# A change to a kernel

A Trainium2 kernel in Tile for eight cores. Each change is traced through the code before it is run; then its result is given, and at the end why.

## The inputs

From the reference program:

~~~python
kernel_name = 'mk_seq_postln_d1_jaxref_r8_4a5c0c'
_drawn_inputs = setup_float32
def setup_float32(seed: int=0):
    np.random.seed(seed)
    _w = jnp.asarray
    def _L0_attn_setup():
        import jax, jax.numpy as jnp
        import numpy as np
        B, T, C, NF = (8, 256, 128, 64)
        EPS = 1e-06
        def mmnorm(x):
            return x / (jnp.max(jnp.abs(x), axis=-1, keepdims=True) + EPS)
        def _scanner(y, x, freq_W, freq_b, out_W, out_b):
            z = jnp.concatenate([y, x], axis=-1)
            f = z @ freq_W + freq_b
            z = jnp.concatenate([jnp.sin(f), jnp.cos(f)], -1) @ out_W + out_b
            return mmnorm(z)
        key = jax.random.key(0)
        ks = jax.random.split(key, 8)
        def w(k, shape, fan_in):
            return jax.random.normal(k, shape, jnp.float32) * (1.0 / np.sqrt(fan_in))
        return {'x': jax.random.normal(ks[0], (B, T, C), jnp.float32), 'attn_W': w(ks[1], (C, 2 * C), C), 'attn_b': jnp.zeros((2 * C,), jnp.float32), 'freq_W': w(ks[2], (2 * C, NF), 2 * C), 'freq_b': jnp.zeros((NF,), jnp.float32), 'out_W': w(ks[3], (2 * NF, C), 2 * NF), 'out_b': jnp.zeros((C,), jnp.float32), 'proj_W': w(ks[4], (C, C), C), 'proj_b': jnp.zeros((C,), jnp.float32), 'identity': jax.random.uniform(ks[5], (C,), jnp.float32)}
    _L0_attn_in = _L0_attn_setup()
    def _L0_ffn_setup():
        import jax, jax.numpy as jnp
        import numpy as np
        TOP_K = 2
        key = jax.random.key(0)
        k1, k2, k3, k4 = jax.random.split(key, 4)
        B, S, H, I, E = (2, 256, 128, 512, 8)
        return {'hidden_states': jax.random.normal(k1, (B, S, H), jnp.float32), 'gate_w': jax.random.normal(k2, (E, H), jnp.float32) * 0.02, 'gate_up_proj': jax.random.normal(k3, (E, 2 * I, H), jnp.float32) * 0.02, 'down_proj': jax.random.normal(k4, (E, H, I), jnp.float32) * 0.02}
    _L0_ffn_in = _L0_ffn_setup()
    _d = {'L0_attn_x': _L0_attn_in['x'], 'L0_attn_attn_W': _L0_attn_in['attn_W'], 'L0_attn_attn_b': _L0_attn_in['attn_b'], 'L0_attn_freq_W': _L0_attn_in['freq_W'], 'L0_attn_freq_b': _L0_attn_in['freq_b'], 'L0_attn_out_W': _L0_attn_in['out_W'], 'L0_attn_out_b': _L0_attn_in['out_b'], 'L0_attn_proj_W': _L0_attn_in['proj_W'], 'L0_attn_proj_b': _L0_attn_in['proj_b'], 'L0_attn_identity': _L0_attn_in['identity'], 'L0_ffn_gate_w': _L0_ffn_in['gate_w'], 'L0_ffn_gate_up_proj': _L0_ffn_in['gate_up_proj'], 'L0_ffn_down_proj': _L0_ffn_in['down_proj']}
    _x0 = _d['L0_attn_x']
    _d['L0_attn_x'] = jax.random.normal(jax.random.fold_in(jax.random.key(0), 1), (8, 512, 128), dtype=_x0.dtype)
    del _x0
    return _d
def setup_float32(seed=0):
    import zlib
    import numpy as np
    out = dict(_drawn_inputs(seed))
    spreads = {'L0_attn_attn_b': (0.0, 0.1),
     'L0_attn_freq_b': (0.0, 0.1),
     'L0_attn_out_b': (0.0, 0.1),
     'L0_attn_proj_b': (0.0, 0.1)}
    factors = {'L0_ffn_gate_w': 7.786, 'L0_ffn_gate_up_proj': 6.804, 'L0_ffn_down_proj': 6.815}
    for name, (base, spread) in spreads.items():
        noise = np.random.default_rng([zlib.crc32(name.encode()), seed]).standard_normal(out[name].shape)
        drawn = base * np.exp(spread * noise) if base else spread * noise
        out[name] = jnp.asarray(drawn.astype(out[name].dtype))
    for name, factor in factors.items():
        out[name] = (out[name] * factor).astype(out[name].dtype)
    return out
def setup_inputs():
    return {k: jnp.asarray(v).astype(jnp.bfloat16) for k, v in setup_float32(0).items()}
~~~

## The kernel

This version passes the check below. Parts that the changes do not touch are left out, as marked.

~~~python
import math
from contextlib import ExitStack
import concourse.bass as bass
import concourse.tile as tile
from concourse import masks, mybir
from concourse.libnrt import (
    PhysicalAddress,
    get_dma_mask_from_physical,
    logical_to_physical_core_id,
)
A = mybir.AluOpType
F = mybir.ActivationFunctionType
DT = mybir.dt
X = mybir.AxisListType.X
INV2PI = 1.0 / (2.0 * math.pi)
TWO_PI = 6.2831845
MAGIC = 12582912.0
SHIFT = 192.0
EPS_MM = 1e-6
EPS_LN = 1e-5
C = 128
T = 512
NCH = 4
# ... lines 24 to 31 stand in the diff
    def add(self, eng, occ, prio, fn, r=(), w=(), alloc=None, lag=0, post=0):
        o = dict(eng=eng, occ=occ, prio=prio, fn=fn, deps=set(), alloc=[alloc] if alloc else [], i=len(self.ops),
                 toks=set(r) | set(w), lag=lag, post=post, start=None)
        for t in r:
            if t in self.writer:
                o["deps"].add(self.writer[t])
        for t in w:
            if t in self.writer:
                o["deps"].add(self.writer[t])
            o["deps"].update(self.readers.get(t, ()))
        for t in r:
            self.readers.setdefault(t, []).append(o["i"])
        for t in w:
            self.writer[t] = o["i"]
            self.readers[t] = []
        o["deps"].discard(o["i"])
# ... lines 48 to 54 stand in the diff
            for t in o["toks"]:
                users.setdefault(t, []).append(o["i"])
        held = {p: [] for p in self.bufs}
        free = {}
        todo = list(self.ops)
        order = []
        while todo:
            best = None
            for o in todo:
# ... lines 64 to 78 left out
                key = (t + o["lag"], o["prio"], o["i"])
# ... lines 80 to 89 left out
        order.sort(key=lambda o: (o["start"], o["i"]))
# ... lines 91 to 101 left out
def kernel(tc, ins, outs):
    nc = tc.nc
    f32, f16, bf16 = DT.float32, DT.float16, DT.bfloat16
    out = outs[0]
    x_d = ins["L0_attn_x"]
    PE = nc.tensor
    with (
        ExitStack() as stack,
        tc.sbuf_pool(name="cst", bufs=1) as cst,
        tc.sbuf_pool(name="stp", bufs=2) as stp,
        tc.sbuf_pool(name="ffn", bufs=6) as fp,
        tc.psum_pool(name="pA", bufs=3) as pA,
# ... lines 114 to 261 stand in the diff
            return t[key]
        def sb(key, shape, dtype=f32, tag=None, pool=None):
# ... lines 264 to 269 stand in the diff
                if g < 2:
                    PE.transpose(ps[:, j, :], gup_n[:, g, j * C : (j + 1) * C], idb[:])
                else:
                    PE.matmul(
                        ps[:, j, :], dn_n[:].rearrange("p (i j) -> p j i", j=4)[:, j, :], jc[:],
                        start=(j == 0), stop=True, skip_group_check=True,
                    )
        def w_act(g, h):
            nc.scalar.copy(
# ... lines 279 to 281 left out
        def share_w():
            for arm in tc.SwitchCoreId([mybir.EngineType.Pool], n=256):
# ... lines 284 to 286 left out
                for r in range(8):
                    ph = phys(arm, r)
                    pa = PhysicalAddress.from_phys(ph, node_id=arm.node_id_4)
                    d = bass.Dst(wT[:, rank], rid=pa.rid, pnc=pa.pnc, write_sem=wsem.sem)
                    mk = get_dma_mask_from_physical(me, ph) if r != rank else 0xFFFF
                    if mk == 0xFFFF:
                        near.append(d)
                    else:
                        far.append(d)
                        fmask |= mk
                cc.remote_dma_fused(
                    [
                        bass.RemoteDMATransfer(dma_engine_mask=fmask, src=bass.Src(wmine[:]), dsts=far),
                        bass.RemoteDMATransfer(dma_engine_mask=0xFFFF & ~fmask, src=bass.Src(wmine[:]), dsts=near),
                    ]
# ... lines 302 to 311 stand in the diff
        def x_pe(h):
            xp = psum(("xp", h), "C", [P, 2, C])
            for c in range(2):
                PE.matmul(xp[:, c], xT[:, (2 * h + c) * P : (2 * h + c + 1) * P], jc[:], start=(c == 0), stop=False, skip_group_check=True)
                PE.matmul(xp[:, c], pbm[:], jc[:], start=False, stop=True, skip_group_check=True)
        pbm = cst.tile([P, P], f16, name="pbm")
        pbf = cst.tile([P, 1], f32, name="pbf")
        pWT = cst.tile([P, C], f16, name="pWT")
        pWc = cst.tile([P, C], f16, name="pWc")
        def pbm_dve():
            nc.vector.tensor_copy(out=pbf[:], in_=pbc[:])
            nc.vector.tensor_scalar(out=pbm[:], in0=id16[:], scalar1=0.0, scalar2=pbf[:], op0=A.mult, op1=A.add)
        def p1_pe():
            PE.transpose(psum(("p1",), "C", [P, C], bf16)[:], pW[:], idb[:])
        def p2_pe():
            PE.matmul(psum(("p2",), "C", [P, C])[:], pWT[:], jc[:], start=True, stop=True)
# ... lines 328 to 347 stand in the diff
        steps = [1, 2, 4, 8, 16, 32, 64, 128, 256]
        ua = lambda k, i: t["u", k, i][:, 0].rearrange("p h f -> p (h f)")
        ub = lambda k, i: t["u", k, i][:, 1].rearrange("p h f -> p (h f)")
        rot = lambda k, i: t["dg", k, i]
        def f_bias(k, c, n):
            f = psum(("f", k, c), "B", [P, P])
            w = min(n, P)
            rhs = fones[:, P - w : 2 * P - w] if c * P < n else fones[:, P : 2 * P]
            PE.matmul(f[:], fblf, rhs, start=True, stop=False, skip_group_check=True)
        def f_mm(k, c, lo, hi, lhsT, rhs):
            PE.matmul(t["f", k, c][:, lo:hi], lhsT(), rhs(), start=False, stop=False, skip_group_check=True)
        def f_sub(k, c):
            neg = nid16 if k == 0 else nidb
            PE.matmul(t["f", k, c][:], neg[:], t["kk", k, c][:], start=False, stop=True, skip_group_check=True)
        def round_f(k, c):
            if k == 0:
                kk = sb(("kk", k, c), [P, P], f16, f"kf{c}", stp)
# ... lines 365 to 368 left out
                nc.scalar.copy(out=sb(("kk", k, c), [P, P], bf16, f"kk{c}", stp)[:], in_=t["f", k, c][:])
        def a_sin(k, c):
            sc = sb(("sc", k, c), [P, P], f16, f"sc{c}", stp)
            nc.scalar.activation(sc[:], t["f", k, c][:], F.Sin, scale=TWO_PI)
        def z_bias(k, c, w):
            zu = psum(("zu", k, c), "A", [P, 256])
            PE.matmul(zu[:, 0:w], one0[:], brow[:, 0:w], start=True, stop=False, skip_group_check=True)
        def z_mm(k, c, w):
            PE.matmul(t["zu", k, c][:, 0:w], t["sc", k, c][:], rzu[:, 0:w], start=False, stop=True, skip_group_check=True)
# ... lines 378 to 387 left out
        def a_u(k, c):
            u = sb(("u", k, c), [P, 2, 2, 64], f16, f"u{c}", stp)
            uin = t["zu", k, c][:, C:256].rearrange("p (a f) -> p a f", a=2).unsqueeze(2).broadcast_to([P, 2, 2, 64])
            nc.scalar.copy(out=u[:], in_=uin)
        def d_dg(k, c):
            dg = sb(("dg", k, c), [P, P], f16, f"dg{c}", stp)
            nc.vector.tensor_scalar(out=dg[:], in0=id16[:], scalar1=t["r", k, c][:], scalar2=None, op0=A.mult)
        O = dict(fb=14, fm=-5, kk=-24, K=-6, sin=8, zb=-25, z=0, max=20, me=29, r=1, u=-13, dg=-24)
        G = dict(fb=0, zb=100, max=60, u=150, dg=30)
        for k, n in enumerate(steps):
            last = k == len(steps) - 1
# ... lines 399 to 411 stand in the diff
                    if n < P:
                        if c > 0:
                            mms.append((0, n, lambda j=j, c=c: ua(j, c - 1), lambda j=j, c=c, n=n: rot(j, c - 1)[:, P - n : P], src(c - 1)))
                        mms.append((n, P, lambda j=j, c=c: ua(j, c), lambda j=j, c=c, n=n: rot(j, c)[:, 0 : P - n], src(c)))
                    elif c >= n // P:
                        i = c - n // P
                        mms.append((0, P, lambda j=j, i=i: ua(j, i), lambda j=j, i=i: rot(j, i)[:], src(i)))
                    mms.append((0, P, lambda j=j, c=c: ub(j, c), lambda j=j, c=c: rot(j, c)[:], src(c)))
                for lo, hi, l, r_, rd in mms:
                    S.add("pe", MM(hi - lo), pr + O["fm"], lambda k=k, c=c, a=(lo, hi, l, r_): f_mm(k, c, *a), r=rd, w=[f])
                if k == 0:
# ... lines 423 to 434 stand in the diff
                if not last:
                    S.add("act", 264, pr + O["u"], lambda k=k, c=c: a_u(k, c), r=[zu, ("m", k, c)], w=[("u", k, c)], lag=G["u"])
# ... lines 437 to 448 stand in the diff
            nc.vector.tensor_scalar(out=dst, in0=src, scalar1=t[("rs",) + key][:], scalar2=None, op0=A.mult)
        def zT_bias(c):
            PE.matmul(psum(("zT", c), "B", [P, P])[:], brow[:, 0:C], one0[:], start=True, stop=False)
        def zT_mm(c):
            PE.matmul(t["zT", c][:], rzu[:, 0:C], t["sc", L, c][:], start=False, stop=True)
        def d_y(c):
            nc.vector.tensor_tensor(
                out=sb(("yT", c), [P, P], f16)[:], in0=t["zT", c][:], in1=vT[:, c * P : (c + 1) * P], op=A.mult
            )
        def h_mm(c):
# ... lines 459 to 482 stand in the diff
            PE.matmul(lx[:, 0:E], tv, gwT[:], start=True, stop=True, skip_group_check=True)
# ... lines 484 to 518 stand in the diff
            ps = psum(("gu"[s], h, e, jj), "AB"[s], [P, 2, HT])
            for j2 in range(2):
                PE.matmul(ps[:, j2, :], wT[:, e, s * 4 + jj * 2 + j2, :], x1T[:, tk], start=(j2 == 0), stop=True, skip_group_check=True)
        def a_silu(h, e, jj):
            nc.scalar.activation(sb(("s", h, e, jj), [P, 2, HT], bf16)[:], t["g", h, e, jj][:], F.Silu)
        def d_hh(h, e, jj):
            nc.vector.tensor_tensor(
                out=sb(("hh", h, e, jj), [P, 2, HT], bf16)[:], in0=t["u", h, e, jj][:], in1=t["s", h, e, jj][:], op=A.mult
            )
        def down(h, e, jj):
            if jj == 0:
                psum(("y", h, e), "C", [P, 2, C])
            y, hh = t["y", h, e], t["hh", h, e, jj]
            for j2 in range(2):
                for b in range(2):
                    PE.matmul(
                        y[:, b], hh[:, j2].rearrange("k (p b) -> k b p", b=2)[:, b, :],
                        wT[:, e, 8 + jj * 2 + j2, :],
                        start=(jj == 0 and j2 == 0 and b == 0), stop=(jj == 1 and j2 == 1), skip_group_check=True,
                    )
# ... lines 539 to 550 stand in the diff
                rank = arm.logical % 8
                root = phys(arm, 0)
                pa = PhysicalAddress.from_phys(root, node_id=arm.node_id_4)
                if rank == 0:
                    total = sum(
                        bin(get_dma_mask_from_physical(phys(arm, r), root)).count("1") for r in range(1, 8)
                    )
                    cc.wait_inc(hsem[h], total, acquire=[recv[h][:]])
                else:
                    cc.remote_dma(
                        recv[h][:, rank - 1], o_sb[h][:], remote_sem=hsem[h], pid=pa.pnc, routing_id=pa.rid,
# ... lines 562 to 566 left out
        for h in range(2):
            for e in range(E):
                for jj in range(2):
# ... lines 570 to 574 left out
                    S.add("dve", 602, pr, lambda a=(h, e, jj): d_hh(*a), r=[("u", h, e, jj), ("s", h, e, jj)], w=[("hh", h, e, jj)], post=50, alloc=("hh", ("hh", h, e, jj)))
                    y = ("y", h, e)
                    S.add("pe", 264, pr, lambda a=(h, e, jj): down(*a), r=[("hh", h, e, jj)], w=[y], alloc=("C", y) if jj == 0 else None)
                for b in range(2):
                    acc, ce = ("acc", h, b), ("ce", h, b)
                    if b == 0 or e == E - 1:
                        S.add("dve", 263, pr, lambda a=(h, e, b): d_acc(*a), r=[y, ce], w=[acc])
                    else:
                        S.add("act", 251, pr, lambda a=(h, e, b): a_t(*a), r=[y, ce], w=[("t", h, e)])
# ... lines 584 to 592 stand in the diff
            S.issue()
~~~

## The check

Each version is built for the chip and then run in the instruction-level simulator with its race detector on. The run must end, and the outputs must be finite and agree with the reference within bounds. A version can fail by a data race, a semaphore race, a deadlock, NaN or inf, wrong values, a read of memory that it has not written, or a refusal by the build. The simulator fills memory that was never written with NaN and refuses most reads of bytes that still belong to an earlier tile. Tile gives a tile its slot at its first write; tiles of one tag take their slots in the order in which the code first writes them, while other ready work may be reordered; a deadlock over slots is found when the kernel is built. The race detector takes semaphore waits and drains, with what follows from them, as order. Queue order serves between TensorE's matmuls and transposes, except in the row-tile case below; on another engine it does not order a compute instruction's write after an earlier compute instruction's read, whatever the distance. It also counts as data races, when nothing orders them, two engines on one PSUM bank and 32-partition quadrant, reads included; two matmuls from different row tiles of one tiling mode into one bank and quadrant; and two Pool instructions in which different Q7 cores both read or both write the same 16 partitions, the cores being counted from each operand's start partition. A wait on an engine's compute instruction covers its earlier compute instructions. Most reads of SBUF or PSUM bytes last written under another tensor's name are refused, padding included.

## Change 1, to the kernel above

~~~diff
--- before.py
+++ after.py
@@ -24,8 +24,8 @@
 E = 8
 P = 128
 class Order:
-    POST = {"pe": 196, "dve": 150, "act": 190, "pool": 75}
-    SELF = {"pe": 0, "dve": 125, "act": 150, "pool": 75}
+    POST = {"pe": 196, "dve": 150, "act": 165, "pool": 75}
+    SELF = {"pe": 0, "dve": 127, "act": 150, "pool": 75}
     def __init__(self, bufs):
         self.ops, self.bufs = [], bufs
         self.writer, self.readers = {}, {}
@@ -48,7 +48,7 @@
         self.ops.append(o)
     def end(self, d, eng):
         d = self.ops[d]
-        return d["start"] + d["occ"] + (self.SELF if d["eng"] == eng else self.POST)[d["eng"]] + d["post"]
+        return d["start"] + d["occ"] + (self.SELF if d["eng"] == eng else self.POST).get(d["eng"], 0) + d["post"]
     def run(self):
         users = {}
         for o in self.ops:
@@ -114,148 +114,41 @@
         tc.psum_pool(name="pB", bufs=3) as pB,
         tc.psum_pool(name="pC", bufs=2) as pC,
     ):
-        ACT, SP = mybir.EngineType.Activation, mybir.EngineType.SP
+        S = Order({"A": 3, "B": 3, "C": 2, "s": 6, "hh": 6})
+        t = {}
+        def load(eng, key, dst, src, arrival):
+            eng.dma_start(out=dst, in_=src)
+            S.add("dma_" + key, arrival, 0, lambda: None, w=[("in", key)])
         x_tok = cst.tile([P, NCH, C], bf16, name="x_tok")
         xv = x_d[0].rearrange("(c p) d -> p c d", p=P)
-        nc.sync.dma_start(out=x_tok[:, 0:2], in_=xv[:, 0:2])
         aW = cst.tile([P, 2 * C], bf16, name="aW")
-        nc.scalar.dma_start(out=aW[:], in_=ins["L0_attn_attn_W"][:, :])
-        nc.sync.dma_start(out=x_tok[:, 2:4], in_=xv[:, 2:4])
         oW = cst.tile([P, C], bf16, name="oW")
-        nc.scalar.dma_start(out=oW[:], in_=ins["L0_attn_out_W"][:, :])
         fW = cst.tile([P, 2, 64], bf16, name="fW")
-        nc.sync.dma_start(
-            out=fW[:], in_=ins["L0_attn_freq_W"][:, :].rearrange("(a p) f -> p a f", p=P)
+        ab = cst.tile([P, 2], bf16, name="ab")
+        zcol = cst.tile([P, 2], bf16, name="zcol")
+        fbrow = cst.tile([1, 64], bf16, name="fbrow")
+        gup_n = cst.tile([P, 2, 4 * C], bf16, name="gup_n")
+        dn_n = cst.tile([P, 4 * P], bf16, name="dn_n")
+        pW = cst.tile([P, C], bf16, name="pW")
+        pbc = cst.tile([P, 1], bf16, name="pbc")
+        gw = cst.tile([E, C], bf16, name="gw")
+        load(nc.sync, "x0", x_tok[:, 0:2], xv[:, 0:2], 2500)
+        load(nc.scalar, "aW", aW[:], ins["L0_attn_attn_W"][:, :], 2900)
+        load(nc.sync, "fW", fW[:], ins["L0_attn_freq_W"][:, :].rearrange("(a p) f -> p a f", p=P), 3100)
+        load(nc.scalar, "oW", oW[:], ins["L0_attn_out_W"][:, :], 3400)
+        load(nc.sync, "id", zcol[:, 1:2], ins["L0_attn_identity"][:].unsqueeze(1), 3500)
+        load(nc.scalar, "ab", ab[:], ins["L0_attn_attn_b"][:].rearrange("(a p) -> p a", p=P), 3800)
+        load(nc.sync, "fb", fbrow[:], ins["L0_attn_freq_b"][:].unsqueeze(0), 3900)
+        load(nc.scalar, "ob", zcol[:, 0:1], ins["L0_attn_out_b"][:].unsqueeze(1), 4200)
+        load(nc.sync, "x1", x_tok[:, 2:4], xv[:, 2:4], 4500)
+        load(
+            nc.sync, "gup", gup_n[:],
+            ins["L0_ffn_gate_up_proj"][0].rearrange("(s p j) h -> p s (j h)", s=2, p=P), 6500,
         )
-        ab = cst.tile([P, 2], bf16, name="ab")
-        nc.gpsimd.dma_start(
-            out=ab[:], in_=ins["L0_attn_attn_b"][:].rearrange("(a p) -> p a", p=P)
-        )
-        zcol = cst.tile([P, 2], bf16, name="zcol")
-        nc.gpsimd.dma_start(out=zcol[:, 0:1], in_=ins["L0_attn_out_b"][:].unsqueeze(1))
-        nc.gpsimd.dma_start(out=zcol[:, 1:2], in_=ins["L0_attn_identity"][:].unsqueeze(1))
-        fbrow = cst.tile([P, 64], bf16, name="fbrow")
-        nc.vector.memset(fbrow[:], 0.0)
-        nc.sync.dma_start(out=fbrow[0:1, :], in_=ins["L0_attn_freq_b"][:].unsqueeze(0))
-        nc.scalar.dma_start(out=fbrow[32:33, :], in_=ins["L0_attn_freq_b"][:].unsqueeze(0))
-        browb = cst.tile([1, C], bf16, name="browb")
-        nc.sync.dma_start(out=browb[:], in_=ins["L0_attn_out_b"][:].unsqueeze(0))
-        gup_n = cst.tile([P, 2, 4 * C], bf16, name="gup_n")
-        nc.sync.dma_start(
-            out=gup_n[:],
-            in_=ins["L0_ffn_gate_up_proj"][0].rearrange("(s p j) h -> p s (j h)", s=2, p=P),
-        )
-        dn_n = cst.tile([P, 4 * P], bf16, name="dn_n")
-        nc.sync.dma_start(out=dn_n[:], in_=ins["L0_ffn_down_proj"][0])
-        pW = cst.tile([P, C], bf16, name="pW")
-        nc.sync.dma_start(out=pW[:], in_=ins["L0_attn_proj_W"][:, :])
-        pbc = cst.tile([P, 1], bf16, name="pbc")
-        nc.sync.dma_start(out=pbc[:], in_=ins["L0_attn_proj_b"][:].unsqueeze(1))
-        gw = cst.tile([E, C], bf16, name="gw")
-        nc.sync.dma_start(out=gw[:], in_=ins["L0_ffn_gate_w"][:, :])
-        id16 = cst.tile([P, P], f16, name="id16")
-        masks.make_identity(nc, id16[:])
-        idb = cst.tile([P, P], bf16, name="idb")
-        nc.vector.tensor_copy(out=idb[:], in_=id16[:])
-        nid16 = cst.tile([P, P], f16, name="nid16")
-        nc.vector.tensor_scalar(
-            out=nid16[:], in0=id16[:], scalar1=-1.0, scalar2=None, op0=A.mult
-        )
-        jc = cst.tile([P, P], f16, name="jc")
-        nc.vector.tensor_scalar(
-            out=jc[:], in0=id16[:], scalar1=-1.0 / C, scalar2=None, op0=A.add
-        )
-        nidb = cst.tile([P, P], bf16, name="nidb")
-        nc.vector.tensor_copy(out=nidb[:], in_=nid16[:])
-        nhalf = cst.tile([P, 1], f32, name="nhalf")
-        nc.vector.memset(nhalf[:], -0.5)
-        warm = cst.tile([P, 1], f32, name="warm")
-        nc.scalar.activation(warm[:], nhalf[:], F.Silu)
-        one0 = cst.tile([P, P], f16, name="one0")
-        nc.vector.memset(one0[:], 0.0)
-        nc.vector.memset(one0[0:1, :], 1.0)
-        fones = cst.tile([P, 2 * P], f16, name="fones")
-        nc.vector.memset(fones[:], 0.0)
-        nc.vector.memset(fones[0:1, :], 1.0)
-        nc.vector.memset(fones[32:33, :], 1.0)
-        nc.vector.memset(fones[64:65, 0:P], 1.0)
-        nc.vector.memset(fones[96:97, :], 1.0)
-        zl = cst.tile([P, P], f16, name="zl")
-        nc.vector.memset(zl[:], 0.0)
-        brow = cst.tile([P, 256], f16, name="brow")
-        nc.vector.memset(brow[:], 0.0)
-        fbl = cst.tile([P, 2, 64], f16, name="fbl")
-        nc.vector.memset(fbl[:], 0.0)
-        recv = [cst.tile([P, E - 1, 2, C], bf16, name=f"recv{h}") for h in range(2)]
-        for h in range(2):
-            nc.gpsimd.memset(recv[h][:], 0.0)
-        wT = cst.tile([P, E, 12, P], bf16, name="wT")
-        wd = cst.tile([P, 2, 2, 64], f16, name="wd")
-        for h in range(2):
-            nc.vector.tensor_scalar(
-                out=wd[:, :, h, :], in0=fW[:], scalar1=INV2PI, scalar2=None, op0=A.mult
-            )
-        wab = cst.tile([P, 2, 64], f16, name="wab")
-        nc.vector.tensor_copy(out=wab[:], in_=wd[:, :, 0, :])
-        wabf = wab[:].rearrange("p a f -> p (a f)")
-        abf = cst.tile([P, 2], f32, name="abf")
-        nc.vector.tensor_copy(out=abf[:], in_=ab[:])
-        nc.vector.tensor_copy(out=zl[:, 0:1], in_=zcol[:, 0:1])
-        nc.vector.tensor_copy(out=zl[:, 64:65], in_=zcol[:, 1:2])
-        xT = cst.tile([P, T], bf16, name="xT")
-        qT = cst.tile([P, T], f16, name="qT")
-        for h in range(2):
-            hs = slice(h * 256, h * 256 + 256)
-            xT_ps = pC.tile([P, 256], bf16, name=f"xT_ps{h}", tag="c")
-            for c in range(2):
-                PE.transpose(xT_ps[:, c * P : (c + 1) * P], x_tok[:, h * 2 + c, :], idb[:])
-            nc.vector.tensor_copy(out=xT[:, hs], in_=xT_ps[:])
-            q_ps = pB.tile([P, 256], f32, name=f"q_ps{h}", tag="f")
-            PE.matmul(q_ps[:], aW[:, 0:C], xT[:, hs], start=True, stop=True)
-            nc.scalar.activation(qT[:, hs], q_ps[:], F.Identity, bias=abf[:, 0:1])
-        b_ps = pA.tile([P, P], f32, name="b_ps", tag="zu")
-        PE.matmul(b_ps[:], zl[:], wabf, start=True, stop=True)
-        fbf = cst.tile([P, 2, 64], f32, name="fbf")
-        for h in range(2):
-            nc.vector.tensor_scalar(
-                out=fbf[:, h, :], in0=fbrow[:], scalar1=INV2PI, scalar2=0.25 * h,
-                op0=A.mult, op1=A.add,
-            )
-        fbh = cst.tile([P, 2, 64], f16, name="fbh")
-        nc.vector.tensor_copy(out=fbh[:], in_=fbf[:])
-        nc.vector.tensor_copy(out=fbl[0:1], in_=fbh[0:1])
-        nc.vector.tensor_sub(out=fbl[32:33], in0=fbf[32:33], in1=fbh[32:33])
-        nc.vector.tensor_copy(
-            out=fbl[64:65], in_=b_ps[64:65, 0:64].unsqueeze(1).broadcast_to([1, 2, 64])
-        )
-        nc.vector.memset(fbl[96:97], SHIFT)
-        fblf = fbl[:].rearrange("p a f -> p (a f)")
-        nc.vector.tensor_copy(out=brow[0:1, 0:C], in_=browb[:])
-        nc.vector.tensor_copy(out=brow[0:1, C:256], in_=b_ps[0:1, :])
-        oWT_ps = pC.tile([P, P], bf16, name="oWT_ps", tag="c")
-        PE.transpose(oWT_ps[:], oW[:], idb[:])
-        oWT = cst.tile([P, P], f16, name="oWT")
-        nc.vector.tensor_copy(out=oWT[:], in_=oWT_ps[:])
-        rzu = cst.tile([P, 256], f16, name="rzu")
-        nc.vector.tensor_copy(out=rzu[:, 0:C], in_=oW[:])
-        m_ps = pC.tile([P, P], f32, name="m_ps", tag="c")
-        PE.matmul(m_ps[:], oWT[:], wabf, start=True, stop=True)
-        nc.vector.tensor_copy(out=rzu[:, C:256], in_=m_ps[:])
-        vT = cst.tile([P, T], f32, name="vT")
-        xpb = cst.tile([P, NCH, C], f32, name="xpb")
-        gwT = cst.tile([P, E], bf16, name="gwT")
-        wmine = cst.tile([P, 12, P], bf16, name="wmine")
-        def phys(arm, r):
-            return logical_to_physical_core_id(arm.logical - arm.logical % 8 + r, arm.node_id_4, trn_type="TRN2")
-        cc = stack.enter_context(
-            tc.collective(
-                replica_groups=[list(range(8))],
-                shared_outs=[wT[:], recv[0][:], recv[1][:]], sems=3,
-            )
-        )
-        wsem, *hsem = cc.sems
-        S = Order({"A": 3, "B": 3, "C": 2, "s": 6, "hh": 6})
-        t = {}
+        load(nc.sync, "dn", dn_n[:], ins["L0_ffn_down_proj"][0], 7500)
+        load(nc.sync, "pW", pW[:], ins["L0_attn_proj_W"][:, :], 8200)
+        load(nc.sync, "pb", pbc[:], ins["L0_attn_proj_b"][:].unsqueeze(1), 8800)
+        load(nc.sync, "gw", gw[:], ins["L0_ffn_gate_w"][:, :], 9400)
         def psum(key, pool, shape, dtype=f32):
             p, tag = {"A": (pA, "zu"), "B": (pB, "f"), "C": (pC, "c")}[pool]
             t[key] = p.tile(shape, dtype, name="_".join(map(str, key)), tag=tag)
@@ -264,6 +157,112 @@
             t[key] = (pool or fp).tile(shape, dtype, name="_".join(map(str, key)), tag=tag or str(key[0]))
             return t[key]
         MM = lambda n: n * 0.515
+        id16 = cst.tile([P, P], f16, name="id16")
+        idb = cst.tile([P, P], bf16, name="idb")
+        nid16 = cst.tile([P, P], f16, name="nid16")
+        nidb = cst.tile([P, P], bf16, name="nidb")
+        jc = cst.tile([P, P], f16, name="jc")
+        nhalf = cst.tile([P, 1], f32, name="nhalf")
+        warm = cst.tile([P, 1], f32, name="warm")
+        one0 = cst.tile([P, P], f16, name="one0")
+        fones = cst.tile([P, 2 * P], f16, name="fones")
+        zl = cst.tile([P, P], f16, name="zl")
+        brow = cst.tile([P, 256], f16, name="brow")
+        fbl = cst.tile([P, 2, 64], f16, name="fbl")
+        xr = [cst.tile([P, C + 1], f32, name=f"xr{c}") for c in range(NCH)]
+        recv = [cst.tile([P, E - 1, 2, C], bf16, name=f"recv{h}") for h in range(2)]
+        wT = cst.tile([P, E, 12, P], bf16, name="wT")
+        wd = cst.tile([P, 2, 2, 64], f16, name="wd")
+        abf = cst.tile([P, 2], f32, name="abf")
+        xT = cst.tile([P, T], bf16, name="xT")
+        qT = cst.tile([P, T], f16, name="qT")
+        fbf = cst.tile([1, 2, 64], f32, name="fbf")
+        oWT = cst.tile([P, P], f16, name="oWT")
+        rzu = cst.tile([P, 256], f16, name="rzu")
+        vT = cst.tile([P, T], f32, name="vT")
+        xpb = cst.tile([P, NCH, C], f32, name="xpb")
+        gwT = cst.tile([P, E], bf16, name="gwT")
+        wmine = cst.tile([P, 12, P], bf16, name="wmine")
+        V = nc.vector
+        def dve(occ, fn, r=(), w=(), prio=-100, **k):
+            S.add("dve", occ, prio, fn, r=r, w=w, **k)
+        with tc.manual_schedule(engines={mybir.EngineType.Pool}):
+            masks.make_identity(nc, id16[:])
+            for h in range(2):
+                nc.gpsimd.memset(recv[h][:], 0.0)
+        S.add("pool", 600, -100, lambda: None, w=[("id",)], post=100)
+        S.add("pool", 3100, -100, lambda: None, r=[("id",)], w=[("recv",)])
+        dve(10, lambda: V.memset(nhalf[:], -0.5), w=[("nhalf",)])
+        S.add("act", 1400, -100, lambda: nc.scalar.activation(warm[:], nhalf[:], F.Silu), r=[("nhalf",)])
+        dve(141, lambda: V.memset(fbl[:], 0.0), w=[("fbl0",)])
+        dve(141, lambda: V.memset(fbl[96:97], SHIFT), r=[("fbl0",)], w=[("fbl96",)])
+        dve(74, lambda: V.memset(zl[:], 0.0), w=[("zl0",)])
+        dve(141, lambda: V.memset(brow[:], 0.0), w=[("brow0",)])
+        dve(141, lambda: V.memset(fones[:], 0.0), w=[("fo0",)])
+        for i, (row, sl) in enumerate(((0, slice(0, 256)), (32, slice(0, 256)), (64, slice(0, P)), (96, slice(0, 256)))):
+            dve(200, lambda row=row, sl=sl: V.memset(fones[row : row + 1, sl], 1.0), r=[("fo0",)], w=[("fones", i)])
+        fones_r = [("fones", i) for i in range(4)]
+        dve(74, lambda: V.memset(one0[:], 0.0), w=[("o0",)])
+        dve(141, lambda: V.memset(one0[0:1, :], 1.0), r=[("o0",)], w=[("one0",)])
+        dve(102, lambda: V.tensor_copy(out=idb[:], in_=id16[:]), r=[("id",)], w=[("idb",)])
+        dve(102, lambda: V.tensor_scalar(out=nid16[:], in0=id16[:], scalar1=-1.0, scalar2=None, op0=A.mult), r=[("id",)], w=[("nid",)])
+        dve(102, lambda: V.tensor_copy(out=nidb[:], in_=nid16[:]), r=[("nid",)], w=[("nidb",)], prio=-40)
+        dve(102, lambda: V.tensor_scalar(out=jc[:], in0=id16[:], scalar1=-1.0 / C, scalar2=None, op0=A.add), r=[("id",)], w=[("jc",)], prio=-30)
+        for c in range(NCH):
+            dve(10, lambda c=c: V.memset(xr[c][:, C : C + 1], math.sqrt(EPS_LN * C)), w=[("xr1", c)], prio=-30)
+        dve(240, lambda: V.tensor_scalar(
+            out=wd[:], in0=fW[:].unsqueeze(2).broadcast_to([P, 2, 2, 64]), scalar1=INV2PI, scalar2=None, op0=A.mult),
+            r=[("in", "fW")], w=[("wd",)])
+        wabf = wd[:, :, 0, :]
+        dve(70, lambda: V.tensor_copy(out=zl[:, 64:65], in_=zcol[:, 1:2]), r=[("in", "id"), ("zl0",)], w=[("zl", 1)])
+        dve(70, lambda: V.tensor_copy(out=zl[:, 0:1], in_=zcol[:, 0:1]), r=[("in", "ob"), ("zl0",)], w=[("zl", 0)])
+        dve(70, lambda: V.tensor_copy(out=abf[:], in_=ab[:]), r=[("in", "ab")], w=[("abf",)])
+        for h in range(2):
+            dve(102, lambda h=h: V.tensor_scalar(
+                out=fbf[:, h, :], in0=fbrow[:], scalar1=INV2PI, scalar2=0.25 * h, op0=A.mult, op1=A.add),
+                r=[("in", "fb")], w=[("fbf", h)])
+        dve(135, lambda: V.tensor_copy(out=fbl[0:1], in_=fbf[:]), r=[("fbf", 0), ("fbf", 1), ("fbl0",)], w=[("fblh",)])
+        dve(202, lambda: V.tensor_sub(out=fbl[32:33], in0=fbf[:], in1=fbl[0:1]), r=[("fblh",)], w=[("fbll",)])
+        def b_pe():
+            b = psum(("b",), "A", [P, 256])
+            PE.matmul(b[:, 0:C], zl[:], wabf, start=True, stop=True, skip_group_check=True)
+            PE.matmul(b[:, C : 2 * C], zl[:], id16[:], start=False, stop=True, skip_group_check=True)
+        S.add("pe", 220, -100, b_pe, r=[("zl", 0), ("zl", 1), ("wd",), ("id",)], w=[("b",)], alloc=("A", ("b",)))
+        dve(198, lambda: V.tensor_copy(
+            out=fbl[64:65], in_=t["b",][64:65, 0:64].unsqueeze(1).broadcast_to([1, 2, 64])), r=[("b",), ("fbl0",)], w=[("fbli",)])
+        S.add("act", 158, -100, lambda: nc.scalar.copy(out=brow[0:1, 0:C], in_=t["b",][0:1, C : 2 * C]), r=[("b",), ("brow0",), ("fbli",)], w=[("brow", 0)])
+        S.add("act", 158, -100, lambda: nc.scalar.copy(out=brow[0:1, C : 2 * C], in_=t["b",][0:1, 0:C]), r=[("b",), ("brow0",), ("fbli",)], w=[("brow", 1)])
+        brow_r = [("brow", 0), ("brow", 1), ("one0",)]
+        fblf = fbl[:].rearrange("p a f -> p (a f)")
+        fbl_r = [("fblh",), ("fbll",), ("fbli",), ("fbl96",)] + fones_r
+        def xT_pe(h):
+            ps = psum(("xp_", h), "C", [P, 256], bf16)
+            for c in range(2):
+                PE.transpose(ps[:, c * P : (c + 1) * P], x_tok[:, h * 2 + c, :], idb[:])
+        def q_pe(h):
+            PE.matmul(psum(("q", h), "B", [P, 256])[:], aW[:, 0:C], xT[:, h * 256 : h * 256 + 256], start=True, stop=True)
+        for h in range(2):
+            hs = slice(h * 256, h * 256 + 256)
+            S.add("pe", 214, -100 + h, lambda h=h: xT_pe(h), r=[("in", f"x{h}"), ("idb",)], w=[("xp_", h)], alloc=("C", ("xp_", h)))
+            S.add("dve", 331, -100 + h, lambda h=h, hs=hs: V.tensor_copy(out=xT[:, hs], in_=t["xp_", h][:]), r=[("xp_", h)], w=[("xT", h)])
+            S.add("pe", 213, -100 + h, lambda h=h: q_pe(h), r=[("xT", h), ("in", "aW")], w=[("q", h)], alloc=("B", ("q", h)))
+            S.add("act", 358, -100 + h, lambda h=h, hs=hs: nc.scalar.activation(qT[:, hs], t["q", h][:], F.Identity, bias=abf[:, 0:1]),
+                  r=[("q", h), ("abf",)], w=[("qT", h)])
+        S.add("pe", 107, -80, lambda: PE.transpose(psum(("oWp",), "C", [P, P], bf16)[:], oW[:], idb[:]), r=[("in", "oW"), ("idb",)], w=[("oWp",)], alloc=("C", ("oWp",)))
+        S.add("act", 158, -80, lambda: nc.scalar.copy(out=oWT[:], in_=t["oWp",][:]), r=[("oWp",)], w=[("oWT",)])
+        dve(102, lambda: V.tensor_copy(out=rzu[:, 0:C], in_=oW[:]), r=[("in", "oW")], w=[("rzu", 0)], prio=-80)
+        S.add("pe", 107, -80, lambda: PE.matmul(psum(("mp",), "C", [P, P])[:], oWT[:], wabf, start=True, stop=True), r=[("oWT",), ("wd",)], w=[("mp",)], alloc=("C", ("mp",)))
+        S.add("act", 158, -80, lambda: nc.scalar.copy(out=rzu[:, C:256], in_=t["mp",][:]), r=[("mp",)], w=[("rzu", 1)])
+        rzu_r = [("rzu", 0), ("rzu", 1)]
+        def phys(arm, r):
+            return logical_to_physical_core_id(arm.logical - arm.logical % 8 + r, arm.node_id_4, trn_type="TRN2")
+        cc = stack.enter_context(
+            tc.collective(
+                replica_groups=[list(range(8))],
+                shared_outs=[wT[:], recv[0][:], recv[1][:]], sems=3,
+            )
+        )
+        wsem, *hsem = cc.sems
         def w_pe(g):
             ps = psum(("tw", g), "C", [P, 4, P], bf16 if g < 2 else f32)
             for j in range(4):
@@ -302,10 +301,10 @@
                 )
             cc.wait_inc(wsem, 64, acquire=[wT[:]])
         for g in range(3):
-            S.add("pe", 264, 12, lambda g=g: w_pe(g), w=[("tw", g)], alloc=("C", ("tw", g)), lag=200)
+            S.add("pe", 264, 12, lambda g=g: w_pe(g), r=[("in", "gup" if g < 2 else "dn"), ("idb",), ("jc",)], w=[("tw", g)], alloc=("C", ("tw", g)), lag=200)
             for h in range(2):
                 S.add("act", 264, 12, lambda g=g, h=h: w_act(g, h), r=[("tw", g)], w=[("wm", g, h)], lag=100)
-        S.add("pool", 400, 12, share_w, r=[("wm", g, h) for g in range(3) for h in range(2)], w=[("wT",)], post=6000)
+        S.add("pool", 400, 12, share_w, r=[("recv",)] + [("wm", g, h) for g in range(3) for h in range(2)], w=[("wT",)], post=6000)
         def v_pe(h):
             v_ps = psum(("v_ps", h), "C", [P, 256])
             PE.matmul(v_ps[:], aW[:, C : 2 * C], xT[:, h * 256 : h * 256 + 256], start=True, stop=True)
@@ -328,20 +327,20 @@
         def g_pe():
             PE.transpose(psum(("gwp",), "C", [P, E], bf16)[:], gw[:], idb[0:E, 0:E])
         for h in range(2):
-            S.add("pe", 132, 30, lambda h=h: v_pe(h), w=[("v_ps", h)], alloc=("C", ("v_ps", h)), lag=200)
+            S.add("pe", 132, 30, lambda h=h: v_pe(h), r=[("xT", h), ("in", "aW")], w=[("v_ps", h)], alloc=("C", ("v_ps", h)), lag=200)
             S.add("act", 358, 30, lambda h=h: nc.scalar.activation(
                 vT[:, h * 256 : h * 256 + 256], t["v_ps", h][:], F.Identity, bias=abf[:, 1:2]),
                 r=[("v_ps", h)], w=[("vT", h)], lag=100)
-        S.add("dve", 260, 31, pbm_dve, w=[("pbm",)], lag=100)
+        S.add("dve", 260, 31, pbm_dve, r=[("in", "pb"), ("id",)], w=[("pbm",)], lag=100)
         for h in range(2):
-            S.add("pe", 264, 40, lambda h=h: x_pe(h), r=[("pbm",)], w=[("xp", h)], alloc=("C", ("xp", h)), lag=200)
+            S.add("pe", 264, 40, lambda h=h: x_pe(h), r=[("pbm",), ("xT", h), ("jc",)], w=[("xp", h)], alloc=("C", ("xp", h)), lag=200)
             S.add("act", 264, 40, lambda h=h: nc.scalar.copy(out=xpb[:, h * 2 : h * 2 + 2], in_=t["xp", h][:]),
                 r=[("xp", h)], w=[("xpb", h)], lag=100)
-        S.add("pe", 66, 50, p1_pe, w=[("p1",)], alloc=("C", ("p1",)), lag=200)
+        S.add("pe", 66, 50, p1_pe, r=[("in", "pW"), ("idb",)], w=[("p1",)], alloc=("C", ("p1",)), lag=200)
         S.add("act", 158, 50, lambda: nc.scalar.copy(out=pWT[:], in_=t["p1",][:]), r=[("p1",)], w=[("pWT",)], lag=100)
-        S.add("pe", 66, 50, p2_pe, r=[("pWT",)], w=[("p2",)], alloc=("C", ("p2",)), lag=200)
+        S.add("pe", 66, 50, p2_pe, r=[("pWT",), ("jc",)], w=[("p2",)], alloc=("C", ("p2",)), lag=200)
         S.add("act", 158, 50, lambda: nc.scalar.copy(out=pWc[:], in_=t["p2",][:]), r=[("p2",)], w=[("pWc",)], lag=100)
-        S.add("pe", 66, 55, g_pe, w=[("gwp",)], alloc=("C", ("gwp",)), lag=200)
+        S.add("pe", 66, 55, g_pe, r=[("in", "gw"), ("idb",)], w=[("gwp",)], alloc=("C", ("gwp",)), lag=200)
         S.add("act", 90, 55, lambda: nc.scalar.copy(out=gwT[:], in_=t["gwp",][:]), r=[("gwp",)], w=[("gwT",)], lag=100)
         wa2 = wd[:, 0].rearrange("p h f -> p (h f)")
         wb2 = wd[:, 1].rearrange("p h f -> p (h f)")
@@ -399,13 +398,13 @@
             for c in range(NCH):
                 pr = 3 * k + c
                 f = ("f", k, c)
-                S.add("pe", 66, pr + O["fb"], lambda k=k, c=c, n=n: f_bias(k, c, n), w=[f], alloc=("B", f), lag=G["fb"])
+                S.add("pe", 66, pr + O["fb"], lambda k=k, c=c, n=n: f_bias(k, c, n), r=fbl_r, w=[f], alloc=("B", f), lag=G["fb"])
                 mms = []
                 cs = lambda i: slice(i * P, (i + 1) * P)
                 if k == 0:
                     lo = 1 if c == 0 else 0
-                    mms.append((0, P, lambda: wb2, lambda c=c: qT[:, cs(c)], []))
-                    mms.append((lo, P, lambda: wa2, lambda c=c, lo=lo: qT[:, c * P + lo - 1 : c * P + P - 1], []))
+                    mms.append((0, P, lambda: wb2, lambda c=c: qT[:, cs(c)], [("qT", c // 2), ("wd",)]))
+                    mms.append((lo, P, lambda: wa2, lambda c=c, lo=lo: qT[:, c * P + lo - 1 : c * P + P - 1], [("qT", c // 2), ("qT", max(c - 1, 0) // 2), ("wd",)]))
                 else:
                     j = k - 1
                     src = lambda i: [("u", j, i), ("dg", j, i)]
@@ -423,12 +422,12 @@
                     S.add("dve", 198, pr + O["kk"], lambda k=k, c=c: round_f(k, c), r=[f], w=[("kk", k, c)], post=50)
                 else:
                     S.add("act", 158, pr + O["kk"], lambda k=k, c=c: round_f(k, c), r=[f], w=[("kk", k, c)])
-                S.add("pe", 66, pr + O["K"], lambda k=k, c=c: f_sub(k, c), r=[("kk", k, c)], w=[f])
+                S.add("pe", 66, pr + O["K"], lambda k=k, c=c: f_sub(k, c), r=[("kk", k, c), ("nid",), ("nidb",)], w=[f])
                 S.add("act", 158, pr + O["sin"], lambda k=k, c=c: a_sin(k, c), r=[f], w=[("sc", k, c)])
                 w = C if last else 256
                 zu = ("zu", k, c)
-                S.add("pe", MM(w), pr + O["zb"], lambda k=k, c=c, w=w: z_bias(k, c, w), w=[zu], alloc=("A", zu), lag=G["zb"])
-                S.add("pe", MM(w), pr + O["z"], lambda k=k, c=c, w=w: z_mm(k, c, w), r=[("sc", k, c)], w=[zu])
+                S.add("pe", MM(w), pr + O["zb"], lambda k=k, c=c, w=w: z_bias(k, c, w), r=brow_r, w=[zu], alloc=("A", zu), lag=G["zb"])
+                S.add("pe", MM(w), pr + O["z"], lambda k=k, c=c, w=w: z_mm(k, c, w), r=[("sc", k, c)] + rzu_r, w=[zu])
                 S.add("dve", 198, pr + O["max"], lambda k=k, c=c: d_max(k, c), r=[zu], w=[("m", k, c)], lag=G["max"])
                 S.add("dve", 69, pr + O["me"], lambda k=k, c=c: d_me(k, c), r=[("m", k, c)], w=[("me", k, c)])
                 S.add("dve", 75, pr + O["r"], lambda k=k, c=c: d_r(k, c), r=[("me", k, c)], w=[("r", k, c)])
@@ -437,12 +436,10 @@
                     S.add("dve", 163, pr + O["dg"], lambda k=k, c=c: d_dg(k, c), r=[("r", k, c)], w=[("dg", k, c)], lag=G["dg"])
         L = len(steps) - 1
         x1T = cst.tile([P, T], f16, name="x1T")
-        def d_sq(key, src):
+        def a_sq(key, src):
             v = sb(("ve",) + key, [P, 1], f32, "ve")
-            j = sb(("jk",) + key, [P, C], f32, "jk")
-            nc.vector.tensor_tensor_reduce(
-                out=j[:], in0=src, in1=src, scale=1.0 / C, scalar=EPS_LN, op0=A.mult, op1=A.add, accum_out=v[:]
-            )
+            j = sb(("jk",) + key, [P, C + 1], bf16, "jk")
+            nc.scalar.activation(j[:], src, F.Square, scale=1.0 / math.sqrt(C), accum_out=v[:])
         def g_pow(key):
             nc.gpsimd.tensor_tensor(sb(("rs",) + key, [P, 1], f32, "rs")[:], t[("ve",) + key][:], nhalf[:], A.pow)
         def d_scale(key, dst, src):
@@ -459,24 +456,24 @@
             PE.matmul(psum(("h", c), "A", [P, C])[:], t["yT", c][:], pWc[:], start=True, stop=True)
         def d_xr(c):
             nc.vector.scalar_tensor_tensor(
-                out=sb(("xr", c), [P, C])[:], in0=t["h", c][:], scalar=t["r", L, c][:], in1=xpb[:, c],
+                out=xr[c][:, 0:C], in0=t["h", c][:], scalar=t["r", L, c][:], in1=xpb[:, c],
                 op0=A.mult, op1=A.add,
             )
         def x_T(c):
-            PE.transpose(psum(("xt", c), "C", [P, P], f16)[:], t["x1", c][:], id16[:])
+            PE.transpose(psum(("xt", c), "A", [P, P], f16)[:], t["x1", c][:], id16[:])
         for c in range(NCH):
             pr = 100 + c
-            S.add("pe", 66, pr, lambda c=c: zT_bias(c), w=[("zT", c)], alloc=("B", ("zT", c)), lag=60)
+            S.add("pe", 66, pr, lambda c=c: zT_bias(c), r=brow_r + [("kk", L, c)], w=[("zT", c)], alloc=("B", ("zT", c)), lag=60)
             S.add("pe", 66, pr, lambda c=c: zT_mm(c), r=[("sc", L, c)], w=[("zT", c)])
             S.add("dve", 202, pr, lambda c=c: d_y(c), r=[("zT", c), ("vT", c // 2)], w=[("yT", c)], post=50)
             S.add("pe", 66, pr, lambda c=c: h_mm(c), r=[("yT", c), ("pWc",)], w=[("h", c)], alloc=("A", ("h", c)))
             S.add("dve", 263, pr, lambda c=c: d_xr(c), r=[("h", c), ("r", L, c), ("xpb", c // 2)], w=[("xr", c)])
-            S.add("dve", 200, pr, lambda c=c: d_sq(("a", c), t["xr", c][:]), r=[("xr", c)], w=[("ve", c)])
+            S.add("act", 320, pr, lambda c=c: a_sq(("a", c), xr[c][:]), r=[("xr", c), ("xr1", c)], w=[("ve", c)])
             S.add("pool", 505, pr, lambda c=c: g_pow(("a", c)), r=[("ve", c)], w=[("rs", c)])
-            S.add("dve", 196, pr, lambda c=c: d_scale(("a", c), sb(("x1", c), [P, C], f16)[:], t["xr", c][:]), r=[("rs", c), ("xr", c)], w=[("x1", c)])
-            S.add("pe", 66, pr, lambda c=c: x_T(c), r=[("x1", c)], w=[("xt", c)], alloc=("C", ("xt", c)))
+            S.add("dve", 196, pr, lambda c=c: d_scale(("a", c), sb(("x1", c), [P, C], f16)[:], xr[c][:, 0:C]), r=[("rs", c), ("xr", c)], w=[("x1", c)])
+            S.add("pe", 66, pr, lambda c=c: x_T(c), r=[("x1", c)], w=[("xt", c)], alloc=("A", ("xt", c)))
             S.add("act", 158, pr, lambda c=c: nc.scalar.copy(out=x1T[:, c * P : (c + 1) * P], in_=t["xt", c][:]), r=[("xt", c)], w=[("x1T", c)])
-        ces, accs = {}, {}
+        ces, accs, lxs = {}, {}, {}
         def l_mm(h, b):
             tv = x1T[:, h * 256 : h * 256 + 256].rearrange("k (p b) -> k b p", b=2)[:, b, :]
             lx = psum(("lx", h, b), "C", [P, E + C])
@@ -484,35 +481,37 @@
             PE.matmul(lx[:, E : E + C], tv, jc[:], start=False, stop=True, skip_group_check=True)
         def d_m8(h, b):
             m8 = sb(("m8", h, b), [P, 8])
-            nc.vector.max(out=m8[:], in_=t["lx", h, b][:, 0:E])
+            nc.vector.max(out=m8[:], in_=lxs[h, b][:, 0:E])
         def d_ns(h, b):
             m8 = t["m8", h, b]
             nc.vector.tensor_scalar(
                 out=sb(("ns", h, b), [P, 1])[:], in0=m8[:, 0:1], scalar1=m8[:, 1:2], scalar2=-0.5, op0=A.add, op1=A.mult
             )
         def a_th(h, b):
-            nc.scalar.activation(sb(("th", h, b), [P, E])[:], t["lx", h, b][:, 0:E], F.Tanh, bias=t["ns", h, b][:])
-        def a_acc(h, b):
-            accs[h, b] = cst.tile([P, C], f32, name=f"acc{h}{b}")
-            nc.scalar.copy(out=accs[h, b][:], in_=t["lx", h, b][:, E : E + C])
+            nc.scalar.activation(sb(("th", h, b), [P, E])[:], lxs[h, b][:, 0:E], F.Tanh, bias=t["ns", h, b][:])
+        def a_lx(h, b):
+            w = lxs[h, b] = cst.tile([P, E + C + 1], f32, name=f"lxs{h}{b}")
+            nc.scalar.copy(out=w[:, 0 : E + C], in_=t["lx", h, b][:])
+            accs[h, b] = w[:, E : E + C]
+            nc.gpsimd.memset(w[:, E + C : E + C + 1], math.sqrt(EPS_LN * C))
         def d_sg(h, b):
             nc.vector.tensor_scalar(out=sb(("sg", h, b), [P, E])[:], in0=t["th", h, b][:], scalar1=0.5, scalar2=0.5, op0=A.mult, op1=A.add)
         def d_ce(h, b):
             ces[h, b] = cst.tile([P, E], f32, name=f"ce{h}{b}")
             nc.vector.scalar_tensor_tensor(
-                out=ces[h, b][:], in0=t["lx", h, b][:, 0:E], scalar=t["m8", h, b][:, 1:2], in1=t["sg", h, b][:], op0=A.is_ge, op1=A.mult
+                out=ces[h, b][:], in0=lxs[h, b][:, 0:E], scalar=t["m8", h, b][:, 1:2], in1=t["sg", h, b][:], op0=A.is_ge, op1=A.mult
             )
         for h in range(2):
             for b in range(2):
                 pr = 110 + 2 * h + b
                 lx = ("lx", h, b)
                 S.add("pe", 80, pr, lambda h=h, b=b: l_mm(h, b), r=[("x1T", 2 * h), ("x1T", 2 * h + 1), ("gwT",)], w=[lx], alloc=("C", lx))
-                S.add("dve", 80, pr, lambda h=h, b=b: d_m8(h, b), r=[lx], w=[("m8", h, b)])
+                S.add("act", 165, pr, lambda h=h, b=b: a_lx(h, b), r=[lx], w=[("lxs", h, b), ("acc", h, b)])
+                S.add("dve", 73, pr, lambda h=h, b=b: d_m8(h, b), r=[("lxs", h, b)], w=[("m8", h, b)])
                 S.add("dve", 130, pr, lambda h=h, b=b: d_ns(h, b), r=[("m8", h, b)], w=[("ns", h, b)])
-                S.add("act", 170, pr, lambda h=h, b=b: a_th(h, b), r=[lx, ("ns", h, b)], w=[("th", h, b)])
-                S.add("act", 158, pr, lambda h=h, b=b: a_acc(h, b), r=[lx, ("th", h, b)], w=[("acc", h, b)])
+                S.add("act", 170, pr, lambda h=h, b=b: a_th(h, b), r=[("lxs", h, b), ("ns", h, b)], w=[("th", h, b)])
                 S.add("dve", 70, pr, lambda h=h, b=b: d_sg(h, b), r=[("th", h, b)], w=[("sg", h, b)])
-                S.add("dve", 138, pr, lambda h=h, b=b: d_ce(h, b), r=[lx, ("sg", h, b), ("m8", h, b), ("acc", h, b)], w=[("ce", h, b)])
+                S.add("dve", 138, pr, lambda h=h, b=b: d_ce(h, b), r=[("lxs", h, b), ("sg", h, b), ("m8", h, b)], w=[("ce", h, b)])
         HT = T // 2
         def up_mm(h, e, jj, s):
             tk = slice(h * HT, (h + 1) * HT)
@@ -539,12 +538,12 @@
         def d_acc(h, e, b):
             acc, ce = accs[h, b], ces[h, b]
             nc.vector.scalar_tensor_tensor(
-                out=acc[:], in0=t["y", h, e][:, b], scalar=ce[:, e : e + 1], in1=acc[:], op0=A.mult, op1=A.add
+                out=acc[:], in0=t["y", h, e][:, b], scalar=ce[:, e : e + 1], in1=acc, op0=A.mult, op1=A.add
             )
         def a_t(h, e, b):
             nc.scalar.activation(sb(("t", h, e), [P, C])[:], t["y", h, e][:, b], F.Copy, scale=ces[h, b][:, e : e + 1])
         def g_acc(h, e, b):
-            nc.gpsimd.tensor_tensor(accs[h, b][:], accs[h, b][:], t["t", h, e][:], A.add)
+            nc.gpsimd.tensor_tensor(accs[h, b], accs[h, b], t["t", h, e][:], A.add)
         o_sb = [cst.tile([P, 2, C], bf16, name=f"o_sb{h}") for h in range(2)]
         def send(h):
             for arm in tc.SwitchCoreId([mybir.EngineType.Pool], n=256):
@@ -584,9 +583,9 @@
                         S.add("pool", 409, pr, lambda a=(h, e, b): g_acc(*a), r=[("t", h, e)], w=[acc])
             pr = 200 + (h * E + E) * 10
             for b in range(2):
-                S.add("dve", 200, pr, lambda h=h, b=b: d_sq(("b", h, b), accs[h, b][:]), r=[("acc", h, b)], w=[("ve", h, b)])
+                S.add("act", 320, pr, lambda h=h, b=b: a_sq(("b", h, b), lxs[h, b][:, E:]), r=[("acc", h, b)], w=[("ve", h, b)])
                 S.add("pool", 505, pr, lambda h=h, b=b: g_pow(("b", h, b)), r=[("ve", h, b)], w=[("rs", h, b)])
-                S.add("dve", 196, pr, lambda h=h, b=b: d_scale(("b", h, b), o_sb[h][:, b], accs[h, b][:]), r=[("rs", h, b), ("acc", h, b)], w=[("o", h, b)])
+                S.add("dve", 196, pr, lambda h=h, b=b: d_scale(("b", h, b), o_sb[h][:, b], accs[h, b]), r=[("rs", h, b), ("acc", h, b)], w=[("o", h, b)])
             S.add("pool", 400, pr, lambda h=h: send(h), r=[("o", h, 0), ("o", h, 1)])
         S.run()
         with tc.manual_schedule(engines={mybir.EngineType.PE, mybir.EngineType.Activation, mybir.EngineType.DVE, mybir.EngineType.Pool}):
~~~

### Trace

1. Hunks in order.
- `POST`/`SELF` numbers change, and `end` uses `.get(d["eng"], 0)`.
- Setup becomes `load(...)` calls plus ops in `S`. `fbrow` is `[1, 64]`, `fbf` is `[1, 2, 64]`; `browb`, `fbh` and `wab` go; `xr` becomes four constant `[P, 129]` tiles. Setup PSUM tiles take tags through `psum`.
- `wabf` is now `wd[:, :, 0, :]`. `b` is `[P, 256]` in A; `q` uses B; `xp_`, `oWp` and `mp` use C.
- Tokens are added to `w_pe`, `share_w`, `v_pe`, `x_pe`, `f_bias`, `f_mm`, `f_sub`, `z_bias`, `z_mm`, `zT_bias`.
- `d_sq` on DVE becomes `a_sq` on ACT with 129 columns; `xt` moves from C to A.
- `lx` is copied to the SBUF tile `lxs` `[P, 137]`; `accs` is a slice of it; a Pool memset fills column 136.

2. The `Order` bookkeeping. A `load` adds engine `"dma_x0"` and so on, absent from both dictionaries. `end` looks it up with `.get(d["eng"], 0)`, so the value is start + arrival. The selection body is partly left out, though `free = {}` starts empty for every engine. Emission is sorted by `o["start"]`; a dependent starts at or after its producer's end, so with a correct token the write is emitted first. The question is then which reads have no token.

3. Constants. `make_identity` and the `recv` memsets are emitted directly, before any `S` op runs, so `id16` is traced first. `idb`, `nid16`, `jc` read `("id",)`; `nidb` reads `("nid",)`; `f_sub` reads both. `l_mm` uses `jc` without a token, but depends on `x1T`, which comes through `pWc` from `p2`, which reads `("jc",)`. `g_pow` reads `nhalf`, the first DVE op. `d_dg` and `x_T` read `id16`, already emitted. These close.

4. `fbl`. Row 0: `fbl0`, then `fblh` from `fbf`. Row 32: `V.tensor_sub(out=fbl[32:33], in0=fbf[:], in1=fbl[0:1])`. Could its operands meet the two-quadrant hang? Both SBUF inputs start at partition 0; only the output starts in quadrant 1. The Trainium skill's Vector page makes the hang depend on two SBUF tensor inputs in different quadrants, so this instruction is not one. The value is fp32 minus its f16 rounding, the old low part. Row 64 comes from `b` row 64, row 96 from SHIFT. `fbl_r` lists all four rows and the four `fones` rows.

5. `b_pe`. The first matmul has `start=True` on columns 0:128; the second has `start=False` on 128:256 of the same bank. By the PSUM page the first clears the whole bank's bits and sets only its own columns, so the second overwrites. Output row 0, columns 128:256, is the sum over p of zl[p,0]·id[p,n], that is out_b[n], which is what `browb` supplied. Columns 0:128 of row 0 and row 64 match the old `b_ps`. 256 fp32 is 1 KiB, inside a bank. The readers are DVE (row 64) and ACT (row 0), with the ACT copies behind `("fbli",)`.

6. `wabf` as a `[P, 2, 64]` operand against a `[P, 128]` output, in `b_pe` and `mp`. Elements per partition are 128 on both sides; the step between the two blocks is 128 elements, within one row of `wd` (256 elements). The order a, f equals the old flattened order. The Trainium skill allows later dims as element steps along the partition. Whether the builder demands equal rank is not shown in the printed lines; this stays a residual risk. `mp` reads `("oWT",)` and `("wd",)`.

7. `abf`, which `v`'s activation reads as a bias with only `r=[("v_ps", h)]`. Could that activation be emitted before `abf` is written? Run the times. `x0` lands at 2500; `xT_pe(0)` runs 2500–2714 and ends at 2910 with POST 196. The DVE copy runs 2910–3241 and ends at 3391. `q_pe(0)`, priority −100 and no lag, runs 3391–3604. `oWp` is ready at 3400 and beats `v_pe`'s lag, 3604–3711. `v_pe(0)` then starts near 3711, ends 3843, visible 4039. On DVE: `wd` 3241–3481, `rzu` 3481–3583, `zl` column 64 to 3653, then `abf` when `ab` lands, 3800–3870. The activation cannot start before about 4039 and the copy starts at 3800, so it is emitted later. Even without `oWp` in front, `v_pe` at 3604 gives 3932. The order rests on modelled times rather than on a token, yet those times are constants, so it is the same in every build. `h=1` comes after `x1` at 4500.

8. `qT` indices. c=0 reads 0:127, token 0. c=2 reads 255:383, tokens `qT` 1 and `max(1,0)//2 = 0`, both listed. c=3 reads 383:511, token 1. `wd` is listed.

9. `rzu`, `brow`, `one0`. `z_bias` has `brow_r`, including `("one0",)`; `z_mm` has both `rzu` halves. Rows 1–127 of `brow` are zeroed under `brow0`, which both copies read. `zT_bias` has `brow_r` and `zT_mm` follows `sc`.

10. `a_sq`. Input `xr[c][:]` is 128 values plus √(EPS_LN·128). Squared with scale 1/√128 the sum is Σx²/128 + EPS_LN, the old statistic. Column 128 is written by a DVE memset under `("xr1", c)`, listed as read; columns 0:128 by `d_xr`. Output `jk` is `[P, 129]` bf16, its accumulator fp32; the ScalarE table page says the accumulator adds the fp32 results. `Square` is an ordinary function. `ve` and `jk` rotate through six slots, reused after earlier readers already emitted.

11. `lxs`. ACT writes columns 0:136 from `lx` (8+128), Pool writes column 136. `a_sq` reads `[:, E:]`, columns 8–136, 129 wide, equal to `jk`. The memset is emitted inside the `a_lx` op, before the statistic. Could Pool block on it? It waits for no later instruction; whatever stands ahead in its queue, `share_w` included, does not need `lxs`. `g_acc` and the memset touch disjoint columns, and both start at partition 0, so the same core owns each partition. `accs` is set when `a_lx` runs, and `d_acc` follows token `("acc", h, b)`. `d_ce` now has SBUF inputs all at partition 0. `max` takes eight fp32 from SBUF.

12. Slots. `xt` allocates A in both `psum` and `alloc`; f16 `[P, P]` fits a bank. `b`, `q`, `xp_`, `oWp`, `mp` name the same pool in both places. PE makes each first write in emitted order, and each new tile follows its slot's readers.

13. DMAs. `ab` and `zcol` move to the SP and ACT queues as plain bf16 copies, no cast, legal for HWDGE. The two `zcol` columns are disjoint bytes. `share_w` additionally waits on `("recv",)`, and the memsets still precede the collective.

14. Weighing. No fault is met in the printed lines. The riskiest new access is the activation's read of `abf`, closed by `load(nc.scalar, "ab", ..., 3800)` against `v_ps` not being ready until about 4039; next is the rank of `wabf`. The forecast is a pass, with a build refusal as the likeliest alternative.

Verdict before the run: it passes the check (chance of passing: 80 in 100).

### Result

The version passed the check.

## Why change 1 passed

A near version failed with a data race:

~~~text
concourse.bass_interp.WorkerRaceCondition: Worker process crashed during simulation: 1 (exit code 1)
Worker 1 raised bass_rust.RaceCondition: Multi-core race on recv0_154: prior op issued by core 0, current op issued by core 2 (detected on core 0)
WRITE(recv0_154) without proper synchronization with prior op WRITE(recv0_154) which is core 0 Pool instruction #8, but this WRITE is only synchronized with core 0 Pool instructions through #7.
Prior Instruction I-192 :  PL Memset wait:S[DMAHOSTGEN0_88]>=16 out=[dt.bfloat16@recv0_154_set:[[1792, 128], [1, 1792]]] mode=Const constant=0  layer=timed_kernel
[cut]
~~~

From that version to this one:

~~~diff
--- before.py
+++ after.py
@@ -187,7 +187,10 @@
         def dve(occ, fn, r=(), w=(), prio=-100, **k):
             S.add("dve", occ, prio, fn, r=r, w=w, **k)
-        S.add("pool", 500, -100, lambda: masks.make_identity(nc, id16[:]), w=[("id",)], post=100)
-        for h in range(2):
-            S.add("pool", 1521, -90, lambda h=h: nc.gpsimd.memset(recv[h][:], 0.0), r=[("id",)], w=[("recv", h)])
+        with tc.manual_schedule(engines={mybir.EngineType.Pool}):
+            masks.make_identity(nc, id16[:])
+            for h in range(2):
+                nc.gpsimd.memset(recv[h][:], 0.0)
+        S.add("pool", 600, -100, lambda: None, w=[("id",)], post=100)
+        S.add("pool", 3100, -100, lambda: None, r=[("id",)], w=[("recv",)])
         dve(10, lambda: V.memset(nhalf[:], -0.5), w=[("nhalf",)])
         S.add("act", 1400, -100, lambda: nc.scalar.activation(warm[:], nhalf[:], F.Silu), r=[("nhalf",)])
@@ -302,5 +305,5 @@
             for h in range(2):
                 S.add("act", 264, 12, lambda g=g, h=h: w_act(g, h), r=[("tw", g)], w=[("wm", g, h)], lag=100)
-        S.add("pool", 400, 12, share_w, r=[("recv", 0), ("recv", 1)] + [("wm", g, h) for g in range(3) for h in range(2)], w=[("wT",)], post=6000)
+        S.add("pool", 400, 12, share_w, r=[("recv",)] + [("wm", g, h) for g in range(3) for h in range(2)], w=[("wT",)], post=6000)
         def v_pe(h):
             v_ps = psum(("v_ps", h), "C", [P, 256])
~~~

The place where the near version broke was the zeroing of `recv`, which peers write remotely. An `S.add` callback emits nothing until `S.issue()`, after `cc = stack.enter_context(tc.collective(...))`. The passing version instead emits `nc.gpsimd.memset(recv[h][:], 0.0)` directly under `tc.manual_schedule`, before that entry. The two Pool entries that stand for `make_identity` and the memsets in `S` have `lambda: None`: they emit nothing and only carry modelled times and tokens. The kernel before the change also memset `recv` before entering the collective.

The near version put both memsets in `S.add("pool", 1521, ...)`, hence after the entry. Its message names `recv0_154`, core 0's Memset I-192 as Pool instruction #8, and a write by core 2 synchronized only through #7. Core 2's write is likely `cc.remote_dma(recv[h][:, rank - 1], ...)`; what covers core 0's Pool instructions through #7 is not shown, since the message names no signal. The near version's `("recv", h)` tokens fed `share_w`, but tokens only order emission on one core. Core 0's `cc.wait_inc(hsem[h], total, acquire=[recv[h][:]])` does not supply the order either: it holds core 0's own later accesses of `recv`, not a peer's write after an earlier memset. The GPSIMD page says completion gates what waits on an instruction's semaphore.

The deciding rule, that a remote write must be synchronized past the receiver's own earlier write, comes from the message; the placement comes from the code.

On a chip. No chip run of this version is shown, and a pass in the simulator leaves that open.

The trace in hindsight. The forecast was right. Step 13 decided it, with "the memsets still precede the collective", helped by step 3's "emitted directly, before any `S` op runs"; neither said that a peer's remote write depends on this, and step 14 ranked `abf` as riskiest instead. Steps 2 and 7 rest on the left-out selection lines: the 3800 against 4039 comparison recounts correctly (3711 + 132 + 196 = 4039) but assumes how those lines choose a start. Step 6 left the rank of `wabf` open; the pass settles that the build accepts it and that the `abf` read found written data in this build. No other build of this version is shown.

To carry over. When setup writes to a buffer that peers write remotely are moved into deferred callbacks, check that they are still emitted before the collective that lists the buffer in `shared_outs` is entered. A local scheduling token gives a remote core no order.
